# Parameter and counter names in the scalar engine's projection evacuation of the attention phase

A Trainium2 kernel in raw Bass, reviewed for correctness before it was run.

## The reference

~~~python
import numpy as np
import jax
import jax.numpy as jnp
def _softmax(x, axis=-1):
    return jax.nn.softmax(x, axis=axis)
def _gelu(x):
    return jax.nn.gelu(x, approximate=True)
def _silu(x):
    return jax.nn.silu(x)
def _sigmoid(x):
    return jax.nn.sigmoid(x)
def _layernorm(x, axis=-1, eps=1e-05):
    m = jnp.mean(x, axis=axis, keepdims=True)
    v = jnp.var(x, axis=axis, keepdims=True)
    return (x - m) / jnp.sqrt(v + eps)
def _scatter_add(tgt, idx, src, axis=0):
    return tgt.at[idx].add(src)
def _segment_sum(src, seg, n):
    return jax.ops.segment_sum(src, seg, n)
kernel_name = 'mk_seq_postln_d1_jaxref_r4_d249bf'
def setup_inputs(seed: int=0):
    np.random.seed(seed)
    _w = jnp.asarray
    def _L0_attn_setup():
        import jax, jax.numpy as jnp
        import numpy as np
        E2M1_GRID = jnp.array([0.0, 0.5, 1.0, 1.5, 2.0, 3.0, 4.0, 6.0], dtype=jnp.float32)
        E2M1_MIDS = (E2M1_GRID[1:] + E2M1_GRID[:-1]) / 2.0
        FP4_MAX = 6.0
        FP8_E4M3_MAX = 448.0
        def nvfp4_quant_dequant(w):
            O, I = w.shape
            w16 = w.reshape(O, I // 128, 8, 16)
            amax128 = jnp.max(jnp.abs(w16), axis=(-2, -1))
            outer = amax128 / (FP4_MAX * FP8_E4M3_MAX)
            outer = jnp.where(outer > 0, outer, 1.0)
            amax16 = jnp.max(jnp.abs(w16), axis=-1)
            inner = amax16 / FP4_MAX / outer[..., None]
            inner = inner.astype(jnp.float8_e4m3fn).astype(jnp.float32)
            scale = outer[..., None] * inner
            safe = jnp.where(scale > 0, scale, 1.0)[..., None]
            code = w16 / safe
            a = jnp.abs(code)
            idx = jnp.searchsorted(E2M1_MIDS, a)
            q = E2M1_GRID[idx] * jnp.sign(code)
            return (q * scale[..., None]).reshape(O, I)
        key = jax.random.key(seed)
        k0, k1, k2 = jax.random.split(key, 3)
        B, S, H = (2, 512, 512)
        hidden_states = jax.random.normal(k0, (B, S, H), dtype=jnp.float32)
        w_qkv = jax.random.normal(k1, (3 * H, H), dtype=jnp.float32) * 0.023
        w_o = jax.random.normal(k2, (H, H), dtype=jnp.float32) * 0.023
        w_qkv = nvfp4_quant_dequant(w_qkv)
        w_o = nvfp4_quant_dequant(w_o)
        return {'hidden_states': hidden_states, 'w_qkv': w_qkv, 'w_o': w_o}
    _L0_attn_in = _L0_attn_setup()
    def _L0_ffn_setup():
        import jax, jax.numpy as jnp
        import numpy as np
        BLOCK_SIZE = 32
        HIDDEN_SIZE = 512
        MLP_DIM = 4096
        NVFP4_LUT = jnp.array([0.0, 0.5, 1.0, 1.5, 2.0, 3.0, 4.0, 6.0, 0.0, -0.5, -1.0, -1.5, -2.0, -3.0, -4.0, -6.0], dtype=jnp.float32)
        def dequant_nvfp4(W_packed, scales, block=BLOCK_SIZE):
            N = W_packed.shape[0]
            low = W_packed & 15
            high = W_packed >> 4 & 15
            idx = jnp.stack([low, high], axis=-1).reshape(N, -1)
            vals = NVFP4_LUT[idx]
            K = vals.shape[1]
            vals = vals.reshape(N, K // block, block) * scales[:, :, None]
            return vals.reshape(N, K)
        key = jax.random.key(seed)
        ks = jax.random.split(key, 7)
        x = jax.random.normal(ks[0], (4, 32, HIDDEN_SIZE), dtype=jnp.float32)
        gate_W_packed = jax.random.randint(ks[1], (MLP_DIM, HIDDEN_SIZE // 2), 0, 64, dtype=jnp.int32)
        gate_scales = jax.random.uniform(ks[2], (MLP_DIM, HIDDEN_SIZE // BLOCK_SIZE), dtype=jnp.float32) * 0.1 + 0.001
        up_W_packed = jax.random.randint(ks[3], (MLP_DIM, HIDDEN_SIZE // 2), 0, 64, dtype=jnp.int32)
        up_scales = jax.random.uniform(ks[4], (MLP_DIM, HIDDEN_SIZE // BLOCK_SIZE), dtype=jnp.float32) * 0.1 + 0.001
        down_W_packed = jax.random.randint(ks[5], (HIDDEN_SIZE, MLP_DIM // 2), 0, 64, dtype=jnp.int32)
        down_scales = jax.random.uniform(ks[6], (HIDDEN_SIZE, MLP_DIM // BLOCK_SIZE), dtype=jnp.float32) * 0.1 + 0.001
        return {'x': x, 'gate_W_packed': gate_W_packed, 'gate_scales': gate_scales, 'up_W_packed': up_W_packed, 'up_scales': up_scales, 'down_W_packed': down_W_packed, 'down_scales': down_scales}
    _L0_ffn_in = _L0_ffn_setup()
    _d = {'L0_attn_hidden_states': _L0_attn_in['hidden_states'], 'L0_attn_w_qkv': _L0_attn_in['w_qkv'], 'L0_attn_w_o': _L0_attn_in['w_o'], 'L0_ffn_gate_W_packed': _L0_ffn_in['gate_W_packed'], 'L0_ffn_gate_scales': _L0_ffn_in['gate_scales'], 'L0_ffn_up_W_packed': _L0_ffn_in['up_W_packed'], 'L0_ffn_up_scales': _L0_ffn_in['up_scales'], 'L0_ffn_down_W_packed': _L0_ffn_in['down_W_packed'], 'L0_ffn_down_scales': _L0_ffn_in['down_scales']}
    _x0 = _d['L0_attn_hidden_states']
    _d['L0_attn_hidden_states'] = jax.random.normal(jax.random.fold_in(jax.random.key(seed), 1), (8, 512, 512), dtype=_x0.dtype)
    del _x0
    return _d
def reference(L0_attn_hidden_states, L0_attn_w_qkv, L0_attn_w_o, L0_ffn_gate_W_packed, L0_ffn_gate_scales, L0_ffn_up_W_packed, L0_ffn_up_scales, L0_ffn_down_W_packed, L0_ffn_down_scales):
    def _L0_attn_ref(hidden_states, w_qkv, w_o):
        import jax, jax.numpy as jnp
        import numpy as np
        E2M1_GRID = jnp.array([0.0, 0.5, 1.0, 1.5, 2.0, 3.0, 4.0, 6.0], dtype=jnp.float32)
        E2M1_MIDS = (E2M1_GRID[1:] + E2M1_GRID[:-1]) / 2.0
        FP4_MAX = 6.0
        FP8_E4M3_MAX = 448.0
        def nvfp4_quant_dequant(w):
            O, I = w.shape
            w16 = w.reshape(O, I // 128, 8, 16)
            amax128 = jnp.max(jnp.abs(w16), axis=(-2, -1))
            outer = amax128 / (FP4_MAX * FP8_E4M3_MAX)
            outer = jnp.where(outer > 0, outer, 1.0)
            amax16 = jnp.max(jnp.abs(w16), axis=-1)
            inner = amax16 / FP4_MAX / outer[..., None]
            inner = inner.astype(jnp.float8_e4m3fn).astype(jnp.float32)
            scale = outer[..., None] * inner
            safe = jnp.where(scale > 0, scale, 1.0)[..., None]
            code = w16 / safe
            a = jnp.abs(code)
            idx = jnp.searchsorted(E2M1_MIDS, a)
            q = E2M1_GRID[idx] * jnp.sign(code)
            return (q * scale[..., None]).reshape(O, I)
        B, S, H = hidden_states.shape
        num_heads = 16
        head_dim = H // num_heads
        qkv = jnp.einsum('bsh,oh->bso', hidden_states, w_qkv)
        qkv = qkv.reshape(B, S, 3, num_heads, head_dim)
        qkv = jnp.transpose(qkv, (2, 0, 3, 1, 4))
        q, k, v = (qkv[0], qkv[1], qkv[2])
        scale = 1.0 / jnp.sqrt(jnp.float32(head_dim))
        scores = jnp.einsum('bhqd,bhkd->bhqk', q, k) * scale
        causal = jnp.tril(jnp.ones((S, S), dtype=bool))
        scores = jnp.where(causal, scores, jnp.finfo(scores.dtype).min)
        probs = jax.nn.softmax(scores, axis=-1)
        attn = jnp.einsum('bhqk,bhkd->bhqd', probs, v)
        attn = jnp.transpose(attn, (0, 2, 1, 3)).reshape(B, S, H)
        return jnp.einsum('bsh,oh->bso', attn, w_o)
    def _L0_ffn_ref(x, gate_W_packed, gate_scales, up_W_packed, up_scales, down_W_packed, down_scales):
        import jax, jax.numpy as jnp
        import numpy as np
        BLOCK_SIZE = 32
        HIDDEN_SIZE = 512
        MLP_DIM = 4096
        NVFP4_LUT = jnp.array([0.0, 0.5, 1.0, 1.5, 2.0, 3.0, 4.0, 6.0, 0.0, -0.5, -1.0, -1.5, -2.0, -3.0, -4.0, -6.0], dtype=jnp.float32)
        def dequant_nvfp4(W_packed, scales, block=BLOCK_SIZE):
            N = W_packed.shape[0]
            low = W_packed & 15
            high = W_packed >> 4 & 15
            idx = jnp.stack([low, high], axis=-1).reshape(N, -1)
            vals = NVFP4_LUT[idx]
            K = vals.shape[1]
            vals = vals.reshape(N, K // block, block) * scales[:, :, None]
            return vals.reshape(N, K)
        B, S, H = x.shape
        xt = x.reshape(B * S, H)
        Wg = dequant_nvfp4(gate_W_packed, gate_scales)
        Wu = dequant_nvfp4(up_W_packed, up_scales)
        Wd = dequant_nvfp4(down_W_packed, down_scales)
        gate = jnp.einsum('th,nh->tn', xt, Wg)
        up = jnp.einsum('th,nh->tn', xt, Wu)
        gelu = jnp.tanh(0.7978845608028654 * (gate + 0.044715 * gate ** 3)) * gate * 0.5 + gate * 0.5
        inter = gelu * up
        out = jnp.einsum('tn,hn->th', inter, Wd)
        return out.reshape(B, S, H)
    x = L0_attn_hidden_states
    x = _layernorm(x + _L0_attn_ref(x, L0_attn_w_qkv, L0_attn_w_o), axis=-1)
    x = _layernorm(x + _L0_ffn_ref(x, L0_ffn_gate_W_packed, L0_ffn_gate_scales, L0_ffn_up_W_packed, L0_ffn_up_scales, L0_ffn_down_W_packed, L0_ffn_down_scales), axis=-1)
    return x
_drawn_inputs = setup_inputs
def setup_inputs(seed=0):
    import zlib
    import numpy as np
    out = dict(_drawn_inputs(seed))
    spreads = {}
    factors = {}
    for name, (base, spread) in spreads.items():
        noise = np.random.default_rng([zlib.crc32(name.encode()), seed]).standard_normal(out[name].shape)
        drawn = base * np.exp(spread * noise) if base else spread * noise
        out[name] = jnp.asarray(drawn.astype(out[name].dtype))
    for name, factor in factors.items():
        out[name] = (out[name] * factor).astype(out[name].dtype)
    return out
~~~

## The kernel before

This version passed the check below.

Parts that the change does not touch are left out, as marked.

~~~python
import concourse.bass as bass
from concourse import mybir
F32 = mybir.dt.float32
F32R = mybir.dt.float32r
I32 = mybir.dt.int32
F16 = mybir.dt.float16
ALU = mybir.AluOpType
ACT = mybir.ActivationFunctionType
P = 128
BATCH, SEQ, HID = 8, 512, 512
HEADS = 16
HD = HID // HEADS
MLP = 4096
EPS = 1e-5
SCALE = float(HD) ** -0.5
KC = HID // P
TT = SEQ // P
GROUPS = HEADS // 4
TOK = BATCH * SEQ
MASKED = -1e30
PCOL = [0, 128, 384, 768]
TCOL = [0, 512, 896, 1280]
PW = 1280
TW = 1408
FULL_RATE = 256
STORED_CREDIT = 16
# ... lines 27 to 43 left out
def attention_phase(nc, bank, xT_dram, x_dram, wqkvT, woT, tri, ident_dram, x1_dram, x1T_dram, qk_dram):
# ... lines 45 to 79 left out
    sem = lambda name: nc.alloc_semaphore("a_" + name)
# ... lines 81 to 85 left out
    x_high, x_split = sem("x_high"), sem("x_split")
    proj_done, proj_high, proj_free = sem("proj_done"), sem("proj_high"), sem("proj_free")
    qk_written = sem("qk_written")
    stack_loaded = [sem("stack_loaded0"), sem("stack_loaded1")]
    s_done, s_masked = sem("s_done"), sem("s_masked")
# ... lines 91 to 99 left out
    LAG_EXP, LAG_NORM, LAG_T, LAG_PV, LAG_PAIR = 1, 2, 3, 4, 6
# ... lines 101 to 136 left out
    PRE = 8
# ... lines 138 to 150 left out
    CREDIT = 2
    def batches(eng, body):
        body(0, True, False, True)
        with eng.Fori(1, BATCH - 1) as b:
            body(b, True, True, True)
        body(BATCH - 1, True, True, False)
        body(BATCH, False, True, False)
    SLOTS = HEADS
    block = nc.Block()
    with block as block:
        @block.sync
        def _(sp):
            def load_x(b, c):
                if c >= 2:
                    sp.wait_ge(x_split, b * KC + (c - 1))
                sp.dma_start(xs[:, c % 2, :], xT_dram[c * P:(c + 1) * P, bass.ts(b, SEQ)]).then_inc(x_loaded[c % 2], 16)
            def write_qk(use, which, c):
                sp.wait_ge(proj_free, use + 3)
                sp.dma_start(qk_dram[c % 2, which], qk_stage[:]).then_inc(qk_written, 16)
            def read_stacks(n, c, written):
                wait_apart(sp, passed, qk_written, written * 16)
                for which, dst in enumerate((q_st, k_st)):
                    for j in range(4):
                        part = j % 2 if which == 0 else j // 2
                        src = qk_dram[c % 2, which][:, part, :].rearrange("(g p) t -> p g t", g=4)
                        sp.dma_start(f32(dst[32 * j:32 * j + 32, c % 2, :, :]), src).then_inc(stack_loaded[c % 2], 16)
            load_x(0, 0)
            load_x(0, 1)
            for c in range(KC):
                if c >= 2:
                    sp.wait_ge(w_split, 2 * (c - 1))
                sp.dma_start(w_stage[:, c % 2, 0:3 * HID], wqkvT[c * P:(c + 1) * P, :]).then_inc(w_loaded[c % 2], 16)
                sp.dma_start(w_stage[:, c % 2, 3 * HID:], woT[c * P:(c + 1) * P, :]).then_inc(w_loaded[c % 2], 16)
            load_x(0, 2)
            load_x(0, 3)
            sp.dma_start(mask[:], tri).then_inc(const_loaded, 16)
            sp.dma_start(ident[:], ident_dram).then_inc(const_loaded, 16)
            for i, (kind, c) in enumerate((("q", 0), ("k", 0), ("q", 1), ("k", 1))):
                write_qk(2 * i, "qk".index(kind), c)
                if kind == "k":
                    read_stacks(1, c, 2 * c + 2)
            def body(b, cur, prev, nxt):
                base, todo = use_base(b, cur, prev), projections(cur, prev, nxt)
                for s in range(SLOTS):
                    for kind, c, use, _ in todo.get(s, []):
                        if kind in "qk":
                            if kind == "q":
                                wait_apart(sp, passed, stack_loaded[c % 2], b * 256 + (128 if c >= 2 else 256))
                            write_qk(base + use, "qk".index(kind), c)
                    if s in (3, 7) and cur:
                        wait_apart(sp, passed, s_done, (b * HEADS + s + 1) * TT)
                        read_stacks(None, s // 4 + 2, b * 8 + (6 if s == 3 else 8))
                    if s in (13, 15) and nxt:
                        wait_apart(sp, passed, s_done, (b * HEADS + (12 if s == 13 else 16)) * TT)
                        read_stacks(None, (s - 13) // 2, b * 8 + (10 if s == 13 else 12))
                    if s == 8 and nxt:
                        for k in range(KC):
                            load_x(b + 1, k)
                    if s == 9 and prev:
                        wait_apart(sp, passed, x1_done, b * TT)
                        sp.dma_start(x1_dram[bass.ts(b - 1, SEQ), :].rearrange("(t p) h -> p t h", p=P),
                                     y[:]).then_inc(x1_stored, 16)
                    for t in X1T_SLOTS.get(s, ()):
                        if prev:
                            wait_apart(sp, passed, t_free, x1T_use(b, t, cur) + 3)
                            tok = (b - 1) * SEQ + t * P
                            for part in range(2):
                                sp.dma_start(
                                    x1T_dram[part].rearrange("(c p) t -> p c t", p=P)[:, :, bass.ds(tok, P)],
                                    x1_stage[:, t % 2, part, :].rearrange("p (c t) -> p c t", c=KC)).then_inc(x1T_stored[t % 2], 16)
                    if s == 11 and cur:
                        if prev:
                            wait_apart(sp, passed, t_done, x1T_use(b, 3, cur) + 1)
                            wait_apart(sp, passed, x1_stored, b * 16)
                        sp.dma_start(y[:], x_dram[bass.ts(b, SEQ), :].rearrange("(t p) h -> p t h", p=P)).then_inc(y_loaded, 16)
            batches(sp, body)
            sp.wait_ge(x1_stored, BATCH * 16)
            for stored in x1T_stored:
                sp.wait_ge(stored, BATCH * TT // 2 * 32 + STORED_CREDIT)
        @block.tensor
        def _(pe):
            def three(out, ah, al, bh, bl, at, bt):
                for c in range(KC):
                    pe.matmul(out, at(ah, c), bt(bh, c), start=(c == 0), stop=False)
                    pe.matmul(out, at(ah, c), bt(bl, c), start=False, stop=False)
                    last = pe.matmul(out, at(al, c), bt(bh, c), start=False, stop=(c == KC - 1))
                return last
            def project(use, parity, kind, n):
                pe.wait_ge(proj_free, use + 1)
                out = proj_bank[parity]
                if kind in "qk":
                    col = "qk".index(kind) * HID + n * P
                    last = three(out[:, :], w_h, w_l, x_h, x_l, lambda w, k: w[:, k, col:col + P],
                                 lambda x, k: x[:, k, :])
                elif kind == "out":
                    last = three(out[:, :], a_h, a_l, wo_h, wo_l, lambda a, k: a[:, k, n * P:(n + 1) * P],
                                 lambda w, k: w[:, k, :])
                else:
                    col = 2 * HID + (HID // 2 if kind == "v_second" else 0)
                    last = three(out[:, 0:HID // 2], x_h, x_l, w_h, w_l, lambda x, k: x[:, k, n * P:(n + 1) * P],
                                 lambda w, k: w[:, k, col:col + HID // 2])
                last.then_inc(proj_done, 1)
            def scores(b, s, k):
                use = (b * HEADS + s) * TT + k
                pe.wait_ge(s_masked, use + 1)
                g, st = s % 4, s // 4 % 2
                n = max(P * (k + 1), FULL_RATE)
                pe.matmul(s_bank[k % 2][:, 0:n], q_st[:, st, g, k * P:(k + 1) * P], k_st[:, st, g, 0:n],
                          start=True, stop=True).then_inc(s_done, 1)
            def transpose_probs(use, count, h, k):
                if k == 0:
                    pe.wait_ge(norm_done, count * TT + TT)
                pe.wait_ge(t_free, use + 1)
                for i in range(k, TT):
                    last = pe.transpose(t_bank[k % 2][:, (i - k) * P:(i - k + 1) * P],
                                        probs[:, h % 4, PCOL[i] + k * P:PCOL[i] + (k + 1) * P], ident[:])
                last.then_inc(t_done, 1)
            def values(use, h, k):
                pe.wait_ge(t_free, use + 3)
                n = max(SEQ - k * P, FULL_RATE)
                out = o_bank[h // 2 % 2][:, SEQ - n:SEQ]
                col = TCOL[k] + SEQ - k * P - n
                pe.matmul(out, v_pad[:, k, h, :], pT_h[:, col:col + n],
                          start=(h % 2 == 0 and k == 0), stop=False, skip_group_check=True)
                pe.matmul(out, v_pad[:, k, h, :], pT_l[:, col:col + n],
                          start=False, stop=(h % 2 == 1 and k == TT - 1), skip_group_check=True).then_inc(pv_done, 1)
            def transpose_x1(use, t):
                pe.wait_ge(t_free, use + 1)
                for c in range(KC):
                    first = c // 2 * 256 + c % 2
                    last = pe.transpose(t_bank[t % 2][:, c * P:(c + 1) * P], y[:, t, first:first + 255:2], ident[:])
                last.then_inc(t_done, 1)
            pe.wait_ge(w_split, 2 * KC)
            pe.wait_ge(x_split, KC)
            for i, (kind, c) in enumerate((("q", 0), ("k", 0), ("q", 1), ("k", 1))):
                project(2 * i, 0, kind, c)
                project(2 * i + 1, 1, "v_first", i)
            pe.wait_ge(const_loaded, 32)
            def body(b, cur, prev, nxt):
                base, todo = use_base(b, cur, prev), projections(cur, prev, nxt)
                for s in range(SLOTS):
                    if cur and s % 4 == 0:
                        c = s // 4
                        pe.wait_ge(stack_loaded[c % 2], b * 256 + (c // 2 + 1) * 128)
                    if cur and s == 4:
                        pe.wait_ge(proj_free, base + 2)
                    if cur and s == 12:
                        pe.wait_ge(proj_free, base + uses_before(8, cur, prev, nxt) + 2)
                    t_head, v_head = head_in(b, s, LAG_T, cur, prev), head_in(b, s, LAG_PV, cur, prev)
                    for k in range(TT):
                        if cur:
                            scores(b, s, k)
                        if v_head:
                            if v_head[1] % 2 == 0 and k == 0:
                                if s >= LAG_PV:
                                    pe.wait_ge(o_free, b * 8 + ((s - LAG_PV) // 2 + 1))
                                else:
                                    pe.wait_ge(o_free, b * 8 - ((LAG_PV - s) // 2 - 1))
                            use = (t_use(b, s - 1, k, cur, prev) if s else
                                   t_use(b - 1, SLOTS - 1, k, True, not isinstance(b, int) or b > 1))
                            values(use, v_head[1], k)
                        if t_head:
                            transpose_probs(t_use(b, s, k, cur, prev), *t_head, k)
                    if s == 9 and prev:
                        pe.wait_ge(x1_done, b * TT)
                    for t in X1T_SLOTS.get(s, ()):
                        if prev:
                            transpose_x1(x1T_use(b, t, cur), t)
                    if s == 12 and nxt:
                        pe.wait_ge(x_split, b * KC + 2 * KC)
                    if s == 5 and prev:
                        pe.wait_ge(a_split, b * GROUPS)
                    for kind, n, use, _ in todo.get(s, []):
                        project(base + use, use % 2, kind, n)
            batches(pe, body)
        @block.scalar
        def _(act):
            def copy(out, in_):
                return act.activation(out, in_, ACT.Copy)
            def x_part(b, c):
                act.wait_ge(x_loaded[c % 2], b * 32 + (c // 2 * 16 + 16))
                copy(x_h[:, c, :], xs[:, c % 2, :]).then_inc(x_high, 1)
            def project_high(use, parity, kind, n, writes):
                act.wait_ge(proj_done, use + 1)
                if kind in "qk":
                    act.wait_ge(qk_written, writes * 16)
                    copy(qk_stage[:, 0, :].bitcast(F32R), proj_bank[parity][:, :]).then_inc(proj_high, 1)
                else:
                    first = HEADS // 2 if kind == "v_second" else 0
                    v = proj_bank[parity][:, 0:HID // 2].rearrange("p (g e d) -> p e g d", e=2, d=HD)
                    dst = v_pad[:, n, first:first + HEADS // 2, :].rearrange("p (g e) n -> p e g n", e=2)
                    copy(dst[:, 0, :, 0:HD], v[:, 0, :, :])
                    copy(dst[:, 1, :, HD:2 * HD], v[:, 1, :, :]).then_inc(proj_high, 1)
            x_part(0, 0)
            x_part(0, 1)
            for c in range(KC):
                act.wait_ge(w_loaded[c % 2], 32 * (c // 2 + 1))
                copy(w_h[:, c, :], w_stage[:, c % 2, 0:3 * HID]).then_inc(w_high, 1)
                copy(wo_h[:, c, :], w_stage[:, c % 2, 3 * HID:]).then_inc(w_high, 1)
            x_part(0, 2)
            x_part(0, 3)
            act.wait_ge(zeroed, 1)
            for i, (kind, c) in enumerate((("q", 0), ("k", 0), ("q", 1), ("k", 1))):
                project_high(2 * i, 0, kind, c, i)
                project_high(2 * i + 1, 1, "v_first", i, None)
            def body(b, cur, prev, nxt):
                base, todo = use_base(b, cur, prev), projections(cur, prev, nxt)
                writes = b * 8 + 4
                for s in range(SLOTS):
                    e_head, t_head = head_in(b, s, LAG_EXP, cur, prev), head_in(b, s, LAG_T, cur, prev)
                    v_head, pair = head_in(b, s, LAG_PV, cur, prev), pair_in(b, s, cur, prev)
                    for k in range(TT):
                        if e_head:
                            count, h = e_head
                            n = P * (k + 1)
                            act.wait_ge(s_masked, count * TT + (k + 3))
                            p = probs[:, h % 4, PCOL[k]:PCOL[k] + n]
                            act.activation(p, p, ACT.Exp, bias=neg_max[:, h % 4, k:k + 1], scale=-1.0,
                                           accum_out=row_sum[:, h % 4, k:k + 1]).then_inc(exp_done, 1)
                        if t_head:
                            n = SEQ - k * P
                            act.wait_ge(t_done, t_use(b, s, k, cur, prev) + 1)
                            if v_head:
                                act.wait_ge(pv_done, v_head[0] * TT + (k + 1))
                            copy(pT_h[:, TCOL[k]:TCOL[k] + n], t_bank[k % 2][:, 0:n]).then_inc(t_high, 1)
                        if k == 0 and pair:
                            count, p = pair
                            act.wait_ge(pv_done, count * (2 * TT) + 2 * TT)
                            act.wait_ge(o_free, count + 2)
                            copy(lo_part[:, :], o_bank[p % 2][64:P, :]).then_inc(o_low, 1)
                    for t in X1T_SLOTS.get(s, ()):
                        if prev:
                            act.wait_ge(t_done, x1T_use(b, t, cur) + 1)
                            act.wait_ge(x1T_stored[t % 2], b * 64 - (64 - t // 2 * 32 - STORED_CREDIT))
                            copy(x1_stage[:, t % 2, 0, :].bitcast(F32R), t_bank[t % 2][:, :]).then_inc(t_high, 1)
                    group = group_in(b, s, cur, prev)
                    if group:
                        count, c = group
                        act.wait_ge(o_free, count * 2 + 4)
                        if c == 0 and prev:
                            act.wait_ge(proj_done, base + uses_before(8, cur, prev, nxt))
                        copy(a_h[:, c, :], a_sum[:, :]).then_inc(a_high, 1)
                    if s == 8 and nxt:
                        act.wait_ge(proj_done, base + uses_before(8, cur, prev, nxt))
                    if 8 <= s < 12 and nxt:
                        x_part(b + 1, s - 8)
                    if s == 4 and cur and prev:
                        act.wait_ge(pv_done, b * (HEADS * TT))
                    if s == 12 and nxt:
                        act.wait_ge(pv_done, (b * HEADS + 8) * TT)
                    for kind, n, use, _ in todo.get(s, []):
                        if kind != "out":
                            project_high(base + use, use % 2, kind, n, writes)
                            writes = writes + (kind in "qk")
            batches(act, body)
        @block.vector
        def _(dve):
            def low(out, whole, high):
                return dve.tensor_tensor(out, whole, high, ALU.subtract)
            dve.sem_inc(proj_free, CREDIT)
            dve.sem_inc(t_free, CREDIT)
            dve.sem_inc(s_masked, CREDIT)
            dve.sem_inc(o_free, CREDIT)
            for n in x1T_stored:
                dve.sem_inc(n, STORED_CREDIT)
            dve.memset(neg_half[:], -0.5)
            def x_part(b, c):
                dve.wait_ge(x_high, b * KC + (c + 1))
                low(x_l[:, c, :], xs[:, c % 2, :], f32(x_h[:, c, :])).then_inc(x_split, 1)
            x_part(0, 0)
            x_part(0, 1)
            for c in range(KC):
                dve.wait_ge(w_high, 2 * c + 1)
                low(w_l[:, c, :], w_stage[:, c % 2, 0:3 * HID], f32(w_h[:, c, :])).then_inc(w_split, 1)
                dve.wait_ge(w_high, 2 * c + 2)
                low(wo_l[:, c, :], w_stage[:, c % 2, 3 * HID:], f32(wo_h[:, c, :])).then_inc(w_split, 1)
            x_part(0, 2)
            x_part(0, 3)
            def project_low(high, parity, kind, n):
                dve.wait_ge(proj_high, high + 1)
                if kind in "qk":
                    low(qk_stage[:, 1, :].bitcast(F32R), proj_bank[parity][:, :], qk_stage[:, 0, :]).then_inc(proj_free, 1)
                else:
                    first = HEADS // 2 if kind == "v_second" else 0
                    v = proj_bank[parity][:, 0:HID // 2].rearrange("p (g e d) -> p e g d", e=2, d=HD)
                    dst = v_pad[:, n, first:first + HEADS // 2, :].rearrange("p (g e) n -> p e g n", e=2)
                    low(dst[:, 0, :, 64:64 + HD], v[:, 0, :, :], f32(dst[:, 0, :, 0:HD]))
                    low(dst[:, 1, :, 64 + HD:P], v[:, 1, :, :], f32(dst[:, 1, :, HD:2 * HD])).then_inc(proj_free, 1)
            for i, (kind, c) in enumerate((("q", 0), ("k", 0), ("q", 1), ("k", 1))):
                project_low(2 * i, 0, kind, c)
                project_low(2 * i + 1, 1, "v_first", i)
            dve.wait_ge(const_loaded, 32)
            def add_residual(b, use, parity, t):
                if t == 0:
                    dve.wait_ge(y_loaded, b * 16)
                dve.wait_ge(proj_done, use + 1)
                dve.tensor_tensor(y[:, t, :], proj_bank[parity][:, :], y[:, t, :], ALU.add).then_inc(proj_free, 1)
                dve.wait_ge(proj_free, use + 3)
                dve.bn_stats(stats[:, t, :], y[:, t, :]).then_inc(y_stat, 1)
                wait_apart(dve, passed, y_stat, b * TT - (TT - 1 - t))
                dve.bn_aggr(mean_var[:, t, :], stats[:, t, :]).then_inc(y_agg, 1)
            def body(b, cur, prev, nxt):
                base, todo = use_base(b, cur, prev), projections(cur, prev, nxt)
                for s in range(SLOTS):
                    n_head, t_head = head_in(b, s, LAG_NORM, cur, prev), head_in(b, s, LAG_T, cur, prev)
                    pair, group = pair_in(b, s, cur, prev), group_in(b, s, cur, prev)
                    if n_head:
                        count, h = n_head
                        dve.wait_ge(exp_done, count * TT + TT)
                        dve.reciprocal(row_inv[:, h % 4, :], row_sum[:, h % 4, :]).then_inc(inv_done, 1)
                    for k in range(TT):
                        if cur:
                            n = P * (k + 1)
                            if k == 0 and (s >= 4 or prev):
                                before = (t_use(b, s - 1, TT, cur, prev) if s else
                                          t_use(b - 1, SLOTS - 1, TT, True, not isinstance(b, int) or b > 1))
                                dve.wait_ge(t_done, before)
                            wait_apart(dve, passed, s_done, (b * HEADS + s) * TT + (k + 1))
                            dve.tensor_tensor_reduce(
                                probs[:, s % 4, PCOL[k]:PCOL[k] + n], s_bank[k % 2][:, 0:n], mask[:, SEQ - n:SEQ],
                                -SCALE, 3.0e38, ALU.add, ALU.min, neg_max[:, s % 4, k:k + 1]).then_inc(s_masked, 1)
                        if t_head:
                            n = SEQ - k * P
                            dve.wait_ge(t_high, t_use(b, s, k, cur, prev) + 1)
                            low(pT_l[:, TCOL[k]:TCOL[k] + n], t_bank[k % 2][:, 0:n],
                                f32(pT_h[:, TCOL[k]:TCOL[k] + n])).then_inc(t_free, 1)
                        if k == 0 and pair:
                            count, p = pair
                            dve.wait_ge(o_low, count + 1)
                            if p % 2 == 0 and (p or prev):
                                dve.wait_ge(a_high, (b * GROUPS + p // 2) if s >= LAG_PAIR else (b * GROUPS - (GROUPS - p // 2)))
                            r = 64 * (p % 2)
                            dve.tensor_tensor(a_sum[r:r + 64, :], o_bank[p % 2][0:64, :], lo_part[:, :],
                                              ALU.add).then_inc(o_free, 1)
                    for t in X1T_SLOTS.get(s, ()):
                        if prev:
                            dve.wait_ge(t_high, x1T_use(b, t, cur) + 1)
                            low(x1_stage[:, t % 2, 1, :].bitcast(F32R), t_bank[t % 2][:, :],
                                x1_stage[:, t % 2, 0, :]).then_inc(t_free, 1)
                    if group:
                        count, c = group
                        dve.wait_ge(a_high, count + 1)
                        low(a_l[:, c, :], a_sum[:, :], f32(a_h[:, c, :])).then_inc(a_split, 1)
                    if 8 <= s < 12 and nxt:
                        x_part(b + 1, s - 8)
                    for kind, n, use, high in todo.get(s, []):
                        if kind == "out":
                            add_residual(b, base + use, use % 2, n)
                        else:
                            project_low(high_base(b) + high, use % 2, kind, n)
                    if s == 7 and prev:
                        dve.wait_ge(y_agg, b * TT)
                        dve.tensor_scalar(var_eps[:, :], mean_var[:, :, 1], EPS, None, ALU.add).then_inc(var_done, 1)
                    if s == 8 and prev:
                        dve.wait_ge(pow_done, b)
                        dve.tensor_tensor(newton[:, :], var_eps[:, :], rstd[:, :], ALU.mult).then_inc(newton_step, 1)
                        dve.wait_ge(newton_step, b * 3 - 2)
                        dve.scalar_tensor_tensor(newton[:, :], newton[:, :], -0.5, rstd[:, :], ALU.mult,
                                                 ALU.mult).then_inc(newton_step, 1)
                        dve.wait_ge(newton_step, b * 3 - 1)
                        dve.scalar_tensor_tensor(rstd[:, :], newton[:, :], 1.5, rstd[:, :], ALU.add,
                                                 ALU.mult).then_inc(newton_step, 1)
                        dve.wait_ge(newton_step, b * 3)
                        for t in range(TT):
                            dve.tensor_scalar(y[:, t, :], y[:, t, :], mean_var[:, t, 0:1], rstd[:, t:t + 1],
                                              ALU.subtract, ALU.mult).then_inc(x1_done, 1)
            batches(dve, body)
        @block.gpsimd
        def _(pool):
            pool.memset(f32(pT_h[:]), 0.0)
            pool.memset(f32(pT_l[:]), 0.0)
            pool.memset(f32(v_pad[:]), 0.0).then_inc(zeroed, 1)
            def body(b, cur, prev, nxt):
                for s in range(SLOTS):
                    head = head_in(b, s, LAG_NORM, cur, prev)
                    if head:
                        count, h = head
                        wait_apart(pool, passed, inv_done, count + 1)
                        for k in range(TT):
                            p = probs[:, h % 4, PCOL[k]:PCOL[k] + P * (k + 1)]
                            pool.tensor_scalar(p, p, row_inv[:, h % 4, k:k + 1], 1.0, ALU.mult,
                                               ALU.mult).then_inc(norm_done, 1)
                    if s == 8 and prev:
                        pool.wait_ge(var_done, b)
                        pool.tensor_tensor(rstd[:, :], var_eps[:, :], neg_half[:, :], ALU.pow).then_inc(pow_done, 1)
            batches(pool, body)
TILE = 512
SUPER = 2048
NS = TOK // SUPER
ST = SUPER // TILE
SUB = TILE // P
GW = 256
NG = MLP // GW
STEPS = NG * ST
UNITS = 3
BLOCK = 32
C1, C2 = 0.7978845608028654, 0.044715
def feed_forward_phase(nc, bank, x1_dram, x1T_dram, packed, scales, out_dram):
    plan = Plan(nc)
    x_h = plan("bx_h", [P, KC, SUPER], F32R)
    x_l = plan("bx_l", [P, KC, SUPER], F32R)
    acc = plan("acc", [P, SUPER // P, HID], F32)
    wg = [plan(f"wg_{n}", [P, 2, KC, GW], F32R) for n in "hl"]
    wu = [plan(f"wu_{n}", [P, 2, KC, GW], F32R) for n in "hl"]
    wd = [plan(f"wd_{n}", [P, 2, 2, HID], F32R) for n in "hl"]
    inter = [plan(f"inter_{n}", [P, 2, 2, TILE], F32R) for n in "hl"]
    hid = plan("hid", [P, 2, TILE], F32)
    codes = plan("codes", [P, 2, 512], I32)
    scale = plan("scale", [P, 2, 512], F32)
    bits_a = plan("bits_a", [P, 512], I32)
    bits_b = plan("bits_b", [P, 512], I32)
    w32 = plan("w32", [P, 2, 512], F32)
    stats = plan("bstats", [P, SUPER // P, 6], F32)
    mean_var = plan("bmean_var", [P, SUPER // P, 2], F32)
    var_eps = plan("bvar_eps", [P, SUPER // P], F32)
    std = plan("bstd", [P, SUPER // P], F32)
    rstd = plan("brstd", [P, SUPER // P], F32)
    neg_mean = plan("neg_mean", [P, SUPER // P], F32)
    assert plan.at <= nc.sbuf_usable_end, plan.at
    g_bank, u_bank, d_bank = bank[0:2], bank[2:4], bank[4:8]
    sem = lambda name: nc.alloc_semaphore("b_" + name)
    x_loaded = [sem(f"x_loaded{t}") for t in range(ST)]
    acc_loaded = [sem(f"acc_loaded{t}") for t in range(ST)]
    unit_loaded = [sem("unit_loaded0"), sem("unit_loaded1")]
    bit_step = sem("bit_step")
    w_made, w_high, w_split = sem("w_made"), sem("w_high"), sem("w_split")
    g_done, u_done = sem("g_done"), sem("u_done")
    square_done, poly_done, tanh_done = sem("square_done"), sem("poly_done"), sem("tanh_done")
    gelu_done, hid_done = sem("gelu_done"), sem("hid_done")
    inter_high, inter_split = sem("inter_high"), sem("inter_split")
    d_done, d_added = sem("d_done"), sem("d_added")
    stat_done, agg_done = sem("stat_done"), sem("agg_done")
    var_done, std_done, rstd_done = sem("var_done"), sem("std_done"), sem("rstd_done")
    out_made = sem("out_made")
    passed = sem("passed")
    out_stored = [sem(f"out_stored{t}") for t in range(ST)]
    U_CREDIT = 8
    HID_CREDIT = 2
    SPLIT_CREDIT = 2
    ADD_CREDIT = 4
    OUT_CREDIT = 16
    D_CREDIT = 5
    W_CREDIT = 4
    SPLITW_CREDIT = 2
# ... lines 595 to 610 left out
    with block as block:
        @block.sync
        def _(sp):
# ... lines 614 to 618 left out
            def load_acc(st, t):
                sp.wait_ge(out_stored[t], st * 16 + OUT_CREDIT)
                src = x1_dram[bass.ds(st * SUPER + t * TILE, TILE), :].rearrange("(a p) h -> p a h", p=P)
                sp.dma_start(acc[:, t * SUB:(t + 1) * SUB, :], src).then_inc(acc_loaded[t], 16)
            def load_unit(number, group, u, parity):
                sp.wait_ge(w_made, number * 2 + 2)
                loaded = unit_loaded[parity]
                if u < 2:
                    cols = bass.ts(group, GW)
                    sp.dma_start(half(codes[:, parity, :], u),
                                 packed[u][:, cols].rearrange("(c p) n -> p c n", p=P)).then_inc(loaded, 16)
                    for c in range(2):
                        src = scales[u][c * 8:(c + 1) * 8, cols].unsqueeze(1).broadcast_to([8, 16, GW])
                        sp.dma_start(scale[:, parity, c * GW:(c + 1) * GW], src).then_inc(loaded, 16)
                else:
                    sp.dma_start(codes[:, parity, :], packed[2][bass.ts(group, P), :]).then_inc(loaded, 16)
                    src = scales[2][bass.ts(group, 8), :].unsqueeze(1).broadcast_to([8, 16, HID])
                    sp.dma_start(scale[:, parity, :], src).then_inc(loaded, 32)
            for u in range(UNITS):
                load_unit(u, 0, u, u % 2)
# ... lines 639 to 655 left out
        def _(pe):
# ... lines 657 to 660 left out
            def gate_up(step, w, t):
                for m in range(2):
                    pe.wait_ge(hid_done, step * 2 + (m + 1))
                    for weights, out, done in ((wg, g_bank[m], g_done), (wu, u_bank[m], u_done)):
# ... lines 665 to 668 left out
                        last.then_inc(done, 1)
            def down(step, w, parity):
                pe.wait_ge(inter_split, step * 2 + (2 + SPLIT_CREDIT))
                for q in range(SUB):
                    pe.wait_ge(d_added, step * SUB + (q + 1))
                    for m in range(2):
                        last = three(d_bank[q][:, :], inter, wd, m, 2,
                                     lambda x: x[:, parity, m, q * P:(q + 1) * P],
                                     lambda x: x[:, w, m, :])
                    last.then_inc(d_done, 1)
# ... lines 679 to 723 left out
        def _(dve):
# ... lines 725 to 732 left out
            dve.sem_inc(w_split, SPLITW_CREDIT)
            def unpack(number, loads, u, parity):
                step = number * 5
                dve.wait_ge(unit_loaded[parity], loads * 48)
                dve.wait_ge(w_made, number * 2 + W_CREDIT)
                raw = codes[:, parity, :]
                dve.tensor_scalar(bits_a[:, :], raw, 0xF0, 12, ALU.bitwise_and,
                                  ALU.logical_shift_left).then_inc(bit_step, 1)
# ... lines 741 to 752 left out
                for n in range(2):
                    dve.wait_ge(w_split, number * 2 + (n + 1))
                    dve.scalar_tensor_tensor(w32[:, n, :], value[:, n, :], 2.0 ** 14, scale[:, parity, :],
                                             ALU.mult, ALU.mult).then_inc(w_made, 1)
            for u in range(UNITS):
# ... lines 758 to 822 left out
def program(nc, a, out):
    def internal(name, shape):
        return nc.dram_tensor(name, shape, F32, kind="Internal").ap()
# ... lines 826 to 828 left out
    bank = [nc.alloc_psum_tensor(f"bank{i}", [P, 512], F32) for i in range(8)]
# ... lines 830 to 833 left out
def kernel(L0_attn_hidden_states, L0_attn_w_qkv, L0_attn_w_o, L0_ffn_gate_W_packed, L0_ffn_gate_scales,
# ... lines 835 to 859 left out
    aps = {n: nc.dram_tensor(n, v.shape, mybir.dt.from_np(v.dtype), kind="ExternalInput").ap() for n, v in arrays.items()}
    out = nc.dram_tensor("out", [TOK, HID], F32, kind="ExternalOutput").ap()
# ... lines 862 to 865 left out
~~~

## The change

The scalar engine's helper `project_high` takes the ordinal of a projection and the number of q/k stage stores issued so far. The edit gives these clearer names, `nth` and `sent`, so that the helper's ordinal is not confused with the loop's `use` and the counter says what it counts. The waits, copies and increments are meant to be emitted as before.

~~~diff
--- before.py
+++ after.py
@@ -329,12 +329,12 @@
                 return act.activation(out, in_, ACT.Copy)
             def x_part(b, c):
                 act.wait_ge(x_loaded[c % 2], b * 32 + (c // 2 * 16 + 16))
                 copy(x_h[:, c, :], xs[:, c % 2, :]).then_inc(x_high, 1)
-            def project_high(use, parity, kind, n, writes):
-                act.wait_ge(proj_done, use + 1)
+            def project_high(nth, parity, kind, n, sent):
+                act.wait_ge(proj_done, nth + 1)
                 if kind in "qk":
-                    act.wait_ge(qk_written, writes * 16)
+                    act.wait_ge(qk_written, sent * 16)
                     copy(qk_stage[:, 0, :].bitcast(F32R), proj_bank[parity][:, :]).then_inc(proj_high, 1)
                 else:
                     first = HEADS // 2 if kind == "v_second" else 0
                     v = proj_bank[parity][:, 0:HID // 2].rearrange("p (g e d) -> p e g d", e=2, d=HD)
@@ -354,9 +354,9 @@
                 project_high(2 * i, 0, kind, c, i)
                 project_high(2 * i + 1, 1, "v_first", i, None)
             def body(b, cur, prev, nxt):
                 base, todo = use_base(b, cur, prev), projections(cur, prev, nxt)
-                writes = b * 8 + 4
+                sent = b * 8 + 4
                 for s in range(SLOTS):
                     e_head, t_head = head_in(b, s, LAG_EXP, cur, prev), head_in(b, s, LAG_T, cur, prev)
                     v_head, pair = head_in(b, s, LAG_PV, cur, prev), pair_in(b, s, cur, prev)
                     for k in range(TT):
@@ -399,10 +399,10 @@
                     if s == 12 and nxt:
                         act.wait_ge(pv_done, (b * HEADS + 8) * TT)
                     for kind, n, use, _ in todo.get(s, []):
                         if kind != "out":
-                            project_high(base + use, use % 2, kind, n, writes)
-                            writes = writes + (kind in "qk")
+                            project_high(base + use, use % 2, kind, n, sent)
+                            sent = sent + (kind in "qk")
             batches(act, body)
         @block.vector
         def _(dve):
             def low(out, whole, high):
~~~

## The check

The check is the build for the chip, then a run in the instruction-level simulator with its race detector on. The run must end, and the outputs must be finite and agree with the reference within bounds. The ways it can end:

A. it passes
B. a data race: two accesses to the same memory (SBUF, PSUM or DRAM) that nothing orders, a PSUM bank conflict among them
C. a semaphore race: a wait that different increments can meet, or an increment or clear that is not ordered with a wait and can change what the wait sees
D. deadlock or hang: instructions wait on each other for ever, whether the build finds the cycle, the simulator stops, or the run times out
E. NaN or inf turns up in an output or on the way
F. wrong values: finite, but they differ from the reference by more than the check allows
G. a read of memory that was never written or still holds another tile's data, or an access out of bounds
H. the build refuses the kernel: no space, an operand or instruction that the hardware rules do not allow, or a check of the builder such as low-precision accumulation
I. the chip stops the program with an error

## The review, before the run

The edit touches only the scalar engine's program, so the questions are whether a name is left unbound or bound to something else, and whether any emitted wait value differs.

**Names inside `project_high`.** The old body read `use` once, in `proj_done, use + 1`, and `writes` once, in `qk_written, writes * 16`. Both are renamed along with the signature. The rest of the helper reads `parity`, `kind` and `n`, so no stale `use` or `writes` remains.

**Callers.** All three calls are positional: `project_high(2 * i, 0, kind, c, i)`, `project_high(2 * i + 1, 1, "v_first", i, None)` and `project_high(base + use, use % 2, kind, n, sent)`. A renamed keyword therefore cannot break them. The `None` is never multiplied, because "v_first" is not a substring of "qk".

**Names inside `body`.** `writes` occurred three times: the start value, the argument and the step. All three are now `sent`, and the slot loop between them uses neither name. `sent` is assigned before the loop, so it cannot be read unbound. The loop variable `use` in `for kind, n, use, _` keeps its name, so `use % 2` is intact. `sent` and `nth` are a local and a parameter, so they cannot disturb a name in the omitted lines.

**Counts of `qk_written`.**
- The prologue stores four times, with waits of 0, 16, 32 and 48.
- A full trip adds eight stores, so trip b starts at `b * 8 + 4`. This agrees with the sync engine's `read_stacks` totals of `b * 8 + 6`, `+ 8`, `+ 10` and `+ 12`.
- The trip with `nxt` false makes four stores. The drain trip has only "out" projections, which skip the helper, so its start value is unused.
- `sent + (kind in "qk")` steps only for "q" and "k". On a loop register it builds the same expression as before.

**`qk_stage` reuse.** ACT writes the high half after waiting for every earlier store. DVE writes the low half after `proj_high`. SP stores after `proj_free, use + 3`, which is CREDIT 2 plus that projection's own release. One store is in flight at a time, so multiples of 16 on one semaphore are unambiguous.

**Projection banks.** PE waits `proj_free, use + 1`, and with the credit of 2 this lets two banks alternate. ACT reads after `proj_done, nth + 1`, the same number as `use + 1` before. DVE's subtraction follows ACT's copy through `proj_high`, so bank access order is unchanged.

**Other semaphores and engines.** The increments on `proj_high`, the waits on `pv_done` and the `o_free` credits are untouched. So are the sync, tensor, vector and gpsimd programs and the feed-forward phase.

**Shapes, dtypes, space and numerics.** No access pattern, bitcast, allocation or activation changes. This code allocates with explicit names, and a Python local name does not enter an instruction or a slot.

The place that deserves the least trust is the counter in `body`, carried across slots: a missed rename there would raise an unbound name at build or freeze the wait value. All three occurrences match, so the instruction stream should be that of the version that passed.

A 97%, B 0.5%, C 0.5%, D 0.5%, E 0.1%, F 0.5%, G 0.2%, H 0.6%, I 0.1%.

Forecast: A

## The result

The version passed the check.

## Which parts matter

Each of these was run through the same check:

- the change without its part at lines 333 to 336 (from `def project_high(use, parity, kind, n, writes):`) of the kernel before: passed the check

## Why

The change replaces local names only. The helper's `use` becomes `nth` and its `writes` becomes `sent`; the counter in `body` becomes `sent`. The waits still evaluate to the same numbers, so the order that held before still holds.

**Name binding.** All three calls are positional, for example `project_high(base + use, use % 2, kind, n, sent)`, so a parameter name never meets its caller. Leaving out the part at the helper confirms this. The old signature and its two waits, called with `sent`, also passed. The two halves of the rename are independent.

Inside `body`, the start `sent = b * 8 + 4`, the argument and the step `sent = sent + (kind in "qk")` change together. Had the step kept `writes`, that assignment would make `writes` a local of `body` read before any value, and Python would stop the build (not run).

**The stage `qk_stage`.** This is where a wrong counter would do harm.
- ACT waits `act.wait_ge(qk_written, sent * 16)` before writing the high half.
- DVE waits `dve.wait_ge(proj_high, high + 1)` before writing the low half.
- SP stores only after `sp.wait_ge(proj_free, use + 3)`, which is the credit of 2 plus the release by that projection.

The next store therefore needs a copy that has already waited for all earlier stores. Only one store on `qk_written` is in flight, and a multiple of 16 there can be met in one way only. The Trainium skill page "DMA: Bandwidth & Descriptors" warns that two DMAs in flight on one semaphore can let such a wait pass early; that case does not arise here.

**The numbers.** ACT's copies before the four prologue stores wait for 0, 16, 32 and 48. Trip 0 starts at 0 * 8 + 4 = 4, so its first stage write waits for 64. Trip 1 starts at 12, or 192. The sync engine's `b * 8 + 6`, `b * 8 + 8`, `b * 8 + 10` and `b * 8 + 12` agree with eight stores per full trip.

Had the step been dropped, every q or k write of a trip would wait for the same count. The second could then overwrite the stage while the first store still reads it, a data race (not run). Had the counter run one too high, ACT would wait for a store that comes after its own copy in the order copy, `proj_high`, `proj_free`, store; that chain could not go on, and the run would not end (not run).

**The projection banks.** `act.wait_ge(proj_done, nth + 1)` has the value of the old `use + 1`. PE's `pe.wait_ge(proj_free, use + 1)` with the credit of 2 still alternates two banks. In `body` the bank index comes from `use % 2` in the call, where `use` is the loop variable and was not renamed.

**What the evidence does not settle.** The bodies of `projections`, `use_base` and `uses_before` are left out, so the eight stores per trip are read from the wait values and not counted from the schedule. The helper's rename with the old names in `body` was not run by itself. That the instruction streams are identical follows from the code; no listing compares them.

## On a chip

By reading the code, the change emits the same waits and copies as the version before, so it adds nothing new for a chip to decide. The pass still leaves open what a simulator may not model of real DMA completion timing; no run on a chip is shown. For `qk_written` the exposure is small, because the code keeps one store in flight, which meets the skill page's rule against two DMAs in flight sharing a semaphore.

## The review in hindsight

The forecast was right. Two steps decided it. The first was the count of every occurrence of the old names, with "All three calls are positional", which closed the unbound-name and keyword risks. The run without the helper's part agrees with it.

The second was tracing `qk_stage` through ACT, DVE and SP to "One store is in flight at a time". That shows why the counter's value matters and that it is unchanged.

The statement that the drain trip has only "out" projections rests on `projections`, whose body is left out. It is plausible from the guard `if kind != "out":` and the flags, but not shown. The conclusion does not depend on it, since the rename keeps whatever value the counter had.

## What to carry to other kernels

For a rename, list every read, write and call of the old name in its scope, and check whether calls are positional or by keyword; with positional calls a parameter's name need not match the caller's, as the run without the helper's part shows. Check also that the new name does not hide an outer name which the same scope reads. Where the name is a counter that feeds a semaphore wait, check its start, its use and its step together, and work out the wait values for the first trips. Where a wait for a multiple of 16 on a DMA semaphore is meant for one transfer, check also that no later transfer on that semaphore can be issued before the counted ones have landed, since the skill page on DMA warns that its increments can fill the count.
